# A change to a kernel

A Trainium2 kernel in raw Bass. Each change is traced through the code before it is run; then its result is given, and at the end why.

## The inputs

From the reference program:

~~~python
kernel_name = 'mk_audio_tower_d1_tok_audfeat1024_r4_abd26c'
~~~

The reference program's inputs, by name, type and shape:

~~~text
x: float32 [16, 2048, 64]
L0_tok_W: float32 [1024, 256]
L0_tok_b: float32 [256]
L0_tok_gamma: float32 [1024]
L0_tok_beta: float32 [1024]
L0_attn_W_q: float32 [512, 256]
L0_attn_W_k: float32 [512, 256]
L0_attn_W_v: float32 [256, 256]
L0_attn_W_alpha_w: float32 [512, 256]
L0_attn_W_alpha_b: float32 [512]
L0_attn_W_o: float32 [256, 256]
L0_ffn_w_red: float32 [256, 16]
L0_ffn_wg: float32 [8, 16]
L0_ffn_W1: float32 [8, 256, 512]
L0_ffn_b1: float32 [8, 512]
L0_ffn_W2: float32 [8, 512, 256]
L0_ffn_b2: float32 [8, 256]
~~~

## The kernel

This version passes the check below. Parts that the changes do not touch are left out, as marked.

~~~python
from contextlib import ExitStack
import numpy as np
import concourse.bass as bass
from concourse import mybir
F32 = mybir.dt.float32
F16 = mybir.dt.float16
I32 = mybir.dt.int32
U32 = mybir.dt.uint32
ALU = mybir.AluOpType
ACT = mybir.ActivationFunctionType
AX = mybir.AxisListType.X
P = 128
B, L, DIN = 16, 2048, 64
# ... lines 14 to 19 left out
D = 256
DC = D // P
HEADS, DH = 8, 64
HD = HEADS * DH
E, FF = 8, 512
FC = FF // P
TILES = 2 * B
PAIRS = B // 2
CH = 32
NCH = 2 * P // CH
CT = P // CH
ROWC = D + 2
ROWT = ROWC + E
MIXC = D + E
SLOTS = (B * NTOK + E * (P - 1)) // P
RING = 6
ROUNDS, REST = divmod(SLOTS, RING)
LN_EPS = 1e-5
V_EPS = 1e-8
NEG = -1.0e30
OUT_OF_RANGE = 1 << 20
ROUND = 1.5 * 2 ** 23
WS = 64.0
XS = 32.0
# ... lines 44 to 50 stand in the diff
    def begin(self, n):
        self.base, self.done = n * self.per, 0
    def step(self, instruction):
        instruction.then_inc(self.sem, 1)
        self.done += 1
    def settle(self, hold=lambda engine, value: value):
        self.engine.wait_ge(self.sem, hold(self.engine, self.base + self.done))
    def end(self):
        assert self.done == self.per, (self.done, self.per)
def build(nc, x, tok_W, tok_b, tok_gamma, tok_beta, W_q, W_k, W_v, W_aw, W_ab, W_o,
          w_red, wg, W1, b1, W2, b2, out):
    with ExitStack() as ctx:
        def sb(name, shape, dt=F32):
            return ctx.enter_context(nc.sbuf_tensor(name, shape, dt))
        def sem(name):
            return ctx.enter_context(nc.semaphore(name))
        token_rows = nc.dram_tensor("token_rows", [B, NTOK, ROWC], F32, kind="Internal").ap()
# ... lines 68 to 70 left out
        banks = ctx.enter_context(nc.psum_tensor("banks", [P, 8, 512], F32))
        rows = sb("rows", [P, TILES, ROWT])
        vo = sb("vo", [P, TILES, MIXC])
        w1h = sb("w1h", [P, E * DC, FF], F16)
        w1l = sb("w1l", [P, E * DC, FF], F16)
# ... lines 76 to 79 left out
        wrg = sb("wrg", [P, DC, E])
        ident = sb("ident", [P, P])
        ones = sb("ones", [P, P])
        before = sb("before", [P, P])
# ... lines 84 to 98 left out
        early = sb("early", [P, 6272])
        wtok_h = early[:, 0:1024].bitcast(F16).rearrange("p (k d) -> p k d", k=KC)
        wtok_l = early[:, 1024:2048].bitcast(F16).rearrange("p (k d) -> p k d", k=KC)
        gT_h = early[:, 2048:2562].bitcast(F16).rearrange("p (k g) -> p k g", k=KG)
        gT_l = early[:, 2562:3076].bitcast(F16).rearrange("p (k g) -> p k g", k=KG)
        xg = early[:, 3076:4100].rearrange("p (j r) -> p j r", j=2)
        q_sb = early[:, 4100:4612]
        qk = early[:, 4612:5124]
        al = early[:, 5124:5636]
        sp = early[:, 5636:6148]
        beta_wide = early[:, 4100:5124].rearrange("p (k m) -> p k m", k=KC)
        proj = sb("proj", [P, 3072])
        wqka_h = proj[:, 0:1536].bitcast(F16).rearrange("p (c o) -> p c o", c=DC)
        wqka_l = proj[:, 1536:3072].bitcast(F16).rearrange("p (c o) -> p c o", c=DC)
        wv_h = sb("wv_h", [P, DC, D], F16)
        wv_l = sb("wv_l", [P, DC, D], F16)
        wo_h = sb("wo_h", [P, DC, MIXC], F16)
        wo_l = sb("wo_l", [P, DC, MIXC], F16)
        xn = sb("xn", [P, 2, D])
        xnT_h = sb("xnT_h", [P, DC, 2 * P], F16)
        xnT_l = sb("xnT_l", [P, DC, 2 * P], F16)
        u = sb("u", [P, DC, 2 * P])
        vT_h = sb("vT_h", [P, DC, 2 * P], F16)
        vT_l = sb("vT_l", [P, DC, 2 * P], F16)
        bias_in = early[0:2 * E, 5124:5124 + FF + D]
# ... lines 124 to 134 left out
        stage1 = sb("stage1", [P, 512])
        stage2 = sb("stage2", [P, 512])
        gam_raw = sb("gam_raw", [P, PATCH])
        bet_raw = sb("bet_raw", [P, PATCH])
        gam = sb("gam", [P, KC])
        bet = sb("bet", [P, KC])
        late = {}
        at = 0
        for name, cols in (("bT", 256), ("aT", 256), ("m", 257), ("ea", 256), ("eb", 256), ("r", 257), ("lam", 256)):
            late[name] = proj[:, at:at + cols]
            at += cols
        lam_slots = proj[:, at:at + NCH * SPAN].rearrange("p (c s) -> p c s", c=NCH)
        lam_tile = early[:, 0:4 * HEADS * SPAN].rearrange("p (k f) -> p k f", k=4)
        lam_head = early[:, 4 * HEADS * SPAN:4 * HEADS * SPAN + 2 * P]
        resp = sb("resp", [P, HEADS + 1, SPAN])
        wsum = sb("wsum", [P, 2, CH])
# ... lines 151 to 157 stand in the diff
        def over(cols):
            nonlocal at
            at += cols
            assert at <= TILES * MIXC
            return flat[:, at - cols:at]
        lg = over(256).rearrange("p (t e) -> p t e", e=E)
        oh = over(256).rearrange("p (t e) -> p t e", e=E)
        t8 = over(256).rearrange("p (t e) -> p t e", e=E)
        tot = over(256).rearrange("p (t e) -> p t e", e=E)
        cum = over(256).rearrange("p (t e) -> p t e", e=E)
        cmp8 = over(SLOTS * E).rearrange("p (i e) -> p i e", e=E)
        rt = over(32 * 4)
        mx, mw, sumexp, posf = (rt[:, 32 * i:32 * i + 32] for i in range(4))
        r8 = over(8 * 4)
        ntile, tend, tstart, _ = (r8[:, 8 * i:8 * i + 8] for i in range(4))
        slotf = over(SLOTS)
# ... lines 174 to 177 left out
        in_slot = early[:, 4096:4096 + TILES * SLOTS // 2].bitcast(F16).rearrange("p (t i) -> p t i", t=TILES)
        carried = early[:, 1536:1536 + 2 * TILES * SLOTS].bitcast(F16).rearrange("p (t v i) -> p t v i", t=TILES, v=4)
        at_place = proj[:, 0:TILES * P // 2].bitcast(F16).rearrange("p (t j) -> p t j", t=TILES)
# ... lines 181 to 187 left out
        xr = over(RING * ROWC).rearrange("p (w c) -> p w c", w=RING)
        xnD = over(D)
        xh = over(D // 2).bitcast(F16).rearrange("p (c t) -> p c t", c=DC)
        xl = over(D // 2).bitcast(F16).rearrange("p (c t) -> p c t", c=DC)
# ... lines 192 to 195 left out
        valid = sb("valid", [P, TILES])
        zeros = sb("zeros", [P, TILES])
        pad_pos = sb("pad_pos", [P, TILES])
# ... lines 199 to 204 left out
        id_parts = sb("id_parts", [P, 2, TILES], F16)
        wred_sb = sb("wred_sb", [P, DC, 16])
        wg_sb = sb("wg_sb", [E, 16])
        wg_sq = sb("wg_sq", [E, 16])
        wg_norm = sb("wg_norm", [E, 2])
        tok_b_wide = lst[:, 0:D]
        raw = flat[:, 0:16 * D].rearrange("p (o c) -> p o c", c=D)
        wraw = flat[:, 4096:6144].rearrange("p (k d) -> p k d", k=KC)
        gamma_wide = flat[:, 6144:7168].rearrange("p (k m) -> p k m", k=KC)
        wfull = rows[:].rearrange("p t c -> p (t c)")[:, 4096:6144].rearrange("p (k d) -> p k d", k=KC)
        router_T = wbd[0:16].rearrange("p k m -> p (k m)")[:, 0:D + E]
        names = """consts consts2 const_steps_p wload raw_in_0 raw_in_1 raw_in_2 raw_in_3 raw_in_4 misc_in bias_in tok_b_in factors_in tok_w_in wsplit_hi wsplit_lo
            factors_done gamma_wide_ready beta_wide_ready bias_ready colsum_ready wfull_ready tokw_hi tokw_lo tok_bias_done
            router_in router_norm router_root router_steps router_prep router_t router_centre router_weights router_mm router_done out_mm out_hi out_lo
            x_in xt_ready xt_hi xt_evac gst_done gst_moved gst_steps patch_steps patch_ready patch_root tok_done h_done ln_steps var_ready rstd_ready xn_ready
            xnt_ready xhi_done xlo_done q_ready k_ready al_ready q_copied qk_done al_copied act_steps
            ln_done sp_steps sp_done vt_ready u_steps u_done vh_done vl_done vo_ready vo_copied
# ... lines 222 to 228 stand in the diff
        s = {n: sem(n) for n in names}
        def bank(i, n=512):
            return banks[:, i, 0:n]
        def apart(engine, value):
            if not isinstance(value, int):
                value = engine.snap(engine.to_reg(value))
            engine.wait_ge(s["consts"], 1)
            return value
        block = ctx.enter_context(nc.Block())
        @block.sync
        def _(sp_):
            def load_raw(m, w):
                rows_ = 4 if m < 3 else 2
                at = 4 * m if m < 3 else 12 + 2 * (m - 3)
                sp_.dma_start(raw[:, at:at + rows_, :], w.rearrange("(o p) c -> p o c", p=P)).then_inc(s[f"raw_in_{m}"], 16)
            def load_x(b):
                if not (isinstance(b, int) and b == 0):
# ... lines 246 to 252 left out
            def load_expert_part(n):
                if not (isinstance(n, int) and n == 0):
# ... lines 255 to 268 left out
            sp_.dma_start(alpha_bias[:], W_ab.partition_broadcast(P)).then_inc(s["misc_in"], 16)
# ... lines 270 to 277 left out
            with sp_.Fori(3, B) as b:
# ... lines 279 to 295 left out
            def load_head_decays(p, first=False):
                if not first:
                    sp_.wait_ge(s["q_done"], p)
                for half in range(2):
                    sp_.dma_start(lam_head[64 * half:64 * half + 64, :],
                                  lam_by_head.rearrange("(b h) t -> b h t", h=HEADS)[2 * p + half]
                                  .unsqueeze(0).to_broadcast([NCH, HEADS, 2 * P])).then_inc(s["lam_head_in"], 16)
# ... lines 303 to 305 left out
            with sp_.Fori(1, PAIRS) as p:
# ... lines 307 to 310 left out
        def _(pe):
            mm, tr = nc.tensor.matmul, nc.tensor.transpose
            pe.wait_ge(s["consts"], 1)
            def keep_busy(n):
                for _ in range(n):
                    mm(bank(6), w1h[:, 0, 0:P], w1h[:, 0, :], start=True, stop=True)
            def column_sums():
                pe.wait_ge(s["gamma_wide_ready"], 1)
                pe.wait_ge(s["tok_w_in"], 32)
                for k in range(KC):
                    last = mm(bank(4, D), gamma_wide[:, k, :], wraw[:, k, :], start=(k == 0), stop=(k == KC - 1))
                last.then_inc(s["colsum_ready"], 1)
            def beta_row():
                pe.wait_ge(s["beta_wide_ready"], 1)
                for k in range(KC):
                    last = mm(bank(1, D), beta_wide[:, k, :], wraw[:, k, :], start=(k == 0), stop=(k == KC - 1))
                last.then_inc(s["bias_ready"], 1)
            def turn_weights(n):
                if n >= 3:
                    pe.wait_ge(s["wsplit_lo"], n - 2)
                if n < 6:
                    m, c = n // 2, n % 2
                    pe.wait_ge(s[f"raw_in_{m}"], 16)
                    for o in range(4):
                        last = tr(bank(5 + n % 3)[:, o * P:o * P + P], raw[:, 4 * m + o, c * P:c * P + P], ident[:])
                else:
                    m = n - 6
                    pe.wait_ge(s[f"raw_in_{3 + m}"], 16)
                    for c in range(DC):
                        for o in range(2):
                            last = tr(bank(5 + n % 3)[:, c * D + o * P:c * D + o * P + P],
                                      raw[:, 12 + 2 * m + o, c * P:c * P + P], ident[:])
                last.then_inc(s["wload"], 1)
            def transpose_router():
                pe.wait_ge(s["wfull_ready"], KC)
                pe.wait_ge(s["router_prep"], 1)
                for c in range(DC):
                    tr(banks[0:16, 4, c * P:c * P + P], wred_sb[:, c, :], ident[:])
                tr(banks[0:16, 4, D:D + E], wg_sb[:, :], ident[0:E, 0:E]).then_inc(s["router_t"], 1)
            def multiply_router():
                pe.wait_ge(s["router_weights"], 2)
                for c in range(DC):
                    last = mm(banks[:, 4, c * E:c * E + E], router_T[:, c * P:c * P + P], router_T[:, D:D + E],
                              start=True, stop=True)
                last.then_inc(s["router_mm"], 1)
            def multiply_out():
                pe.wait_ge(s["raw_in_4"], 16)
                pe.wait_ge(s["router_done"], 1)
                for o in range(DC):
                    for c in range(DC):
                        last = mm(banks[:, 4, o * E:o * E + E], raw[:, 14 + c, o * P:o * P + P], wrg[:, c, :],
                                  start=(c == 0), stop=(c == DC - 1))
                last.then_inc(s["out_mm"], 1)
            def transpose_x(b, j):
                if j == 0:
                    pe.wait_ge(s["x_in"], 16 * (b + 1))
                if not (isinstance(b, int) and b == 0 and j == 0):
                    pe.wait_ge(s["xt_evac"], 2 * b + j)
                for k in range(KG):
                    last = tr(bank(0)[:, k * P:k * P + P], xg[:, j, k * P:k * P + P], ident[:])
                last.then_inc(s["xt_ready"], 1)
            def tokenise(b, j):
                if j == 0:
                    pe.wait_ge(s["xt_evac"], 2 * b + 2)
                if not (isinstance(b, int) and b == 0):
                    pe.wait_ge(s["h_done"], 2 * b + j - 1)
                for half in range(2):
                    for k in range(KG):
                        if isinstance(b, int) and b == 0 and j == 0:
                            pe.wait_ge(s["tokw_lo"], KG * half + k + 1)
                        at = j * P + half
                        for x_, w in ((gT_h, wtok_h), (gT_h, wtok_l), (gT_l, wtok_h)):
                            last = mm(bank(2 + j, D), x_[:, k, at:at + P], w[:, KG * half + k, :],
# ... lines 384 to 386 left out
            def transpose_xn(b):
                if not (isinstance(b, int) and b == 0):
                    pe.wait_ge(s["xlo_done"], b)
                for j in range(2):
                    pe.wait_ge(s["xn_ready"], 2 * b + j + 1)
                    for c in range(DC):
                        last = tr(bank(1)[:, c * D + j * P:c * D + j * P + P], xn[:, j, c * P:c * P + P], ident[:])
                last.then_inc(s["xnt_ready"], 1)
            def three(dst, pairs):
                n = 3 * len(pairs)
                i = 0
                for lh, ll, rh, rl in pairs:
                    for a, c in ((lh, rh), (lh, rl), (ll, rh)):
                        last = mm(dst, a, c, start=(i == 0), stop=(i == n - 1))
                        i += 1
                return last
            def project(b, j, first=False, between=None):
                if j == 0:
                    pe.wait_ge(s["xlo_done"], b + 1)
                for m in ((1, 2, 0), (2, 0, 1))[j]:
                    rdy, free = (("q_ready", "q_copied"), ("k_ready", "qk_done"), ("al_ready", "al_copied"))[m]
# ... lines 408 to 413 left out
                    three(bank(4 + m), [(xnT_h[:, c, j * P:j * P + P], xnT_l[:, c, j * P:j * P + P],
                                         wqka_h[:, c, m * HD:m * HD + HD], wqka_l[:, c, m * HD:m * HD + HD])
                                        for c in range(DC)]).then_inc(s[rdy], 1)
            def project_v(b, first=False):
                if not first:
                    pe.wait_ge(s["u_done"], b)
                for o in range(DC):
                    last = three(bank(7)[:, o * D:o * D + D],
                                 [(wv_h[:, c, o * P:o * P + P], wv_l[:, c, o * P:o * P + P], xnT_h[:, c, :], xnT_l[:, c, :])
                                  for c in range(DC)])
                last.then_inc(s["vt_ready"], 1)
            def project_out(b):
                pe.wait_ge(s["vl_done"], b + 1)
                pe.wait_ge(s["q_copied"], 2 * b + 2)
                for j in range(2):
                    last = three(bank((4, 7)[j], MIXC),
                                 [(vT_h[:, c, j * P:j * P + P], vT_l[:, c, j * P:j * P + P], wo_h[:, c, :], wo_l[:, c, :])
                                  for c in range(DC)])
                last.then_inc(s["vo_ready"], 1)
            def step(b, first=False, ahead=2):
                if ahead >= 1:
# ... lines 435 to 441 left out
                if ahead >= 2:
                    transpose_x(b + 2, 0)
                project(b, 1, first, lambda: transpose_x(b + 2, 1) if ahead >= 2 else None)
                project_v(b, first)
                if ahead >= 1:
# ... lines 447 to 455 left out
            turn_weights(2)
            tokenise(0, 1)
            multiply_router()
            turn_weights(3)
            transpose_x(1, 0)
            for n in range(4, 7):
                turn_weights(n)
            multiply_out()
            transpose_x(1, 1)
            turn_weights(7)
            pe.wait_ge(s["wsplit_lo"], 8)
            pe.wait_ge(s["out_hi"], 1)
            pe.wait_ge(s["out_lo"], 1)
            step(0, first=True)
            with pe.Fori(1, B - 2) as b:
# ... lines 471 to 497 stand in the diff
            for k, src in enumerate((bsum, asum)):
# ... lines 499 to 509 stand in the diff
                pe.wait_ge(s["ends_ready"], apart(pe, 4 * p + k + 1))
                if k == 0 and not (isinstance(p, int) and p == 0):
                    pe.wait_ge(s["l_copied"], p)
                last = mm(bank(4, MIXC), ends[:, k, :], vo[:, 4 * p + k, :], start=(k == 0), stop=(k == 3))
                if k == 3:
                    last.then_inc(s["l_ready"], 1)
            def mix(p, k):
                t = 4 * p + k
                b2_, j = k // 2, k % 2
                if not (isinstance(p, int) and t < 2):
# ... lines 520 to 525 stand in the diff
                mm(bank(2 + k % 2, MIXC), qst[64 * b2_:64 * b2_ + 64, j * P:j * P + P], lst[64 * b2_:64 * b2_ + 64, :],
# ... lines 527 to 547 stand in the diff
            mm(bank(1, 256), ones[:], ohf, start=True, stop=True).then_inc(s["counts"], 1)
            pe.wait_ge(s["ids_ready"], 1)
            for q in range(4):
                pe.wait_ge(s["places_ready"], q + 1)
                for t in range(8 * q, 8 * q + 8):
                    last = mm(banks[:, 5, 0:4 * SLOTS], at_place[:, t, :], carried[:, t, :, :].rearrange("p v i -> p (v i)"),
                              start=(t == 0), stop=(t == TILES - 1))
            last.then_inc(s["found_ready"], 1)
            def transpose_rows(i):
                pe.wait_ge(s["xd_ready"], i + 1)
                if not (isinstance(i, int) and i == 0):
                    pe.wait_ge(s["xdl_done"], i)
                for c in range(DC):
                    last = tr(bank(2)[:, c * P:c * P + P], xnD[:, c * P:c * P + P], ident[:])
                last.then_inc(s["xdt_ready"], 1)
            def expert_of(i):
                return pe.value_load(sloti[0:1, bass.ds(i, 1)], min_val=0, max_val=E - 1)
            def up(i, e):
                pe.wait_ge(s["xdl_done"], i + 1)
                if not (isinstance(i, int) and i == 0):
                    pe.wait_ge(s["gelu_done"], i)
                for c in range(DC):
                    for x_, w in ((xh, w1h), (xh, w1l), (xl, w1h)):
                        mm(bank(0), x_[:, c, :], w[:, bass.ds(e * DC + c, 1), :].rearrange("p a b -> p (a b)"),
                           start=(c == 0 and w is w1h and x_ is xh), stop=False)
                mm(bank(0), pick_expert[:, bass.ds(e, 1), :].rearrange("p a b -> p (a b)"), bias_hl[:, 0:FF],
                   start=False, stop=True).then_inc(s["m1_ready"], 1)
            def transpose_gelu(i, w):
                pe.wait_ge(s["gelu_done"], i + 1)
                if not (isinstance(i, int) and i < 2):
                    pe.wait_ge(s["g_done"], i - 1)
                for f in range(FC):
                    last = tr(bank(4 + w)[:, f * P:f * P + P], gel[:, f * P:f * P + P], ident[:])
                last.then_inc(s["gt_ready"], 1)
            def down(i, w, e):
                pe.wait_ge(s["g_done"], i + 1)
                if not (isinstance(i, int) and i == 0):
                    pe.wait_ge(s["y_steps"], i)
                for f in range(FC):
                    for a, w_ in ((gh, w2h), (gh, w2l), (gl, w2h)):
                        mm(bank(3, D), a[:, w, f, :], w_[:, bass.ds(e * FC + f, 1), :].rearrange("p a b -> p (a b)"),
                           start=(f == 0 and w_ is w2h and a is gh), stop=False)
                mm(bank(3, D), pick_expert[:, bass.ds(e, 1), :].rearrange("p a b -> p (a b)"), bias_hl[:, FF:FF + D],
# ... lines 591 to 611 left out
            with pe.Fori(1, ROUNDS) as g:
# ... lines 613 to 618 left out
        def _(act):
            af = nc.scalar.activation
# ... lines 621 to 627 left out
            def weights_hi(n):
# ... lines 629 to 633 left out
                else:
                    dst = (wv_h[:], wo_h[:, :, 0:D])[n - 6]
                    src = src.rearrange("p (c o) -> p c o", c=DC)
                af(dst, src, ACT.Copy, scale=WS).then_inc(s["wsplit_hi"], 1)
            def out_weights_hi():
                act.wait_ge(s["out_mm"], 1)
                af(wo_h[:, :, D:MIXC], banks[:, 4, 0:DC * E].rearrange("p (c e) -> p c e", c=DC), ACT.Copy,
                   scale=WS).then_inc(s["out_hi"], 1)
            def token_weights_hi(k):
                act.wait_ge(s["wfull_ready"], k + 1)
                af(wtok_h[:, k, :], wfull[:, k, :], ACT.Copy).then_inc(s["tokw_hi"], 1)
            steps = Steps(act, s["act_steps"], 2)
            def keep_xT(b, j):
                act.wait_ge(s["xt_ready"], 2 * b + j + 1)
                if not (isinstance(b, int) and b == 0):
                    act.wait_ge(s["tok_done"], 2 * b)
                af(gT_h[:, :, j * P:j * P + P], bank(0).rearrange("p (k g) -> p k g", k=KG), ACT.Copy,
                   scale=XS).then_inc(s["xt_hi"], 1)
            def split_xn(b):
                act.wait_ge(s["xnt_ready"], b + 1)
                if not (isinstance(b, int) and b == 0):
                    act.wait_ge(s["vt_ready"], b)
                af(xnT_h[:].rearrange("p c t -> p (c t)"), bank(1), ACT.Copy).then_inc(s["xhi_done"], 1)
            def copy_q(b, j, first=False):
                act.wait_ge(s["q_ready"], 2 * b + j + 1)
                if not (first and j == 0):
                    act.wait_ge(s["qk_done"], 2 * b + j)
                af(q_sb, bank(4), ACT.Copy).then_inc(s["q_copied"], 1)
            def log_part(b, j, first=False):
                t = 2 * b + j
                steps.begin(t)
                act.wait_ge(s["al_copied"], t + 1)
                if not (first and j == 0):
                    act.wait_ge(s["sp_done"], t)
                steps.step(af(sp, al, ACT.Abs))
                steps.settle()
                steps.step(af(sp, sp, ACT.Exp, scale=-1.0))
                steps.settle()
                steps.end()
                af(sp, sp, ACT.Ln, bias=one_col[:]).then_inc(s["ln_done"], 1)
            def split_v(b):
                act.wait_ge(s["u_done"], b + 1)
                if not (isinstance(b, int) and b == 0):
                    act.wait_ge(s["vo_ready"], b)
                af(vT_h[:].rearrange("p c t -> p (c t)"), u[:].rearrange("p c t -> p (c t)"), ACT.Identity,
                   bias=minus_veps[:]).then_inc(s["vh_done"], 1)
            def keep_vo(b):
                act.wait_ge(s["vo_ready"], b + 1)
                if isinstance(b, int) and b == 0:
                    act.wait_ge(s["wsplit_lo"], 8)
                for j in range(2):
                    af(vo[:, bass.ds(2 * b + j, 1), :].rearrange("p t d -> p (t d)"), bank((4, 7)[j], MIXC), ACT.Copy,
                       scale=1.0 / WS).then_inc(s["vo_copied"], 1)
            def split_expert(n):
                act.wait_ge(s["w_in"], 32 * n + 32)
                af(w1h[:, n, :], stage1[:], ACT.Copy).then_inc(s["w_hi"], 1)
                af(w2h[:, bass.ds(2 * n, 2), :].rearrange("p q d -> p (q d)"), stage2[:], ACT.Copy).then_inc(s["w_hi"], 1)
            def step(b, first=False, ahead=2):
# ... lines 692 to 696 left out
                if ahead >= 2:
# ... lines 698 to 700 left out
                if ahead >= 2:
                    keep_xT(b + 2, 1)
                log_part(b, 1)
                if ahead >= 1:
# ... lines 705 to 709 left out
            keep_xT(0, 1)
            for k in range(KC):
                token_weights_hi(k)
            for n in range(4):
                weights_hi(n)
            keep_xT(1, 0)
            for n in range(4, 7):
                weights_hi(n)
            out_weights_hi()
            keep_xT(1, 1)
            weights_hi(7)
            act.wait_ge(s["bias_in"], 16 * 4)
            af(bias_hi, bias_in, ACT.Copy).then_inc(s["bias_split"], 1)
            split_xn(0)
            step(0, first=True)
            with act.Fori(1, B - 2) as b:
# ... lines 726 to 750 stand in the diff
                act.wait_ge(s["l_ready"], p + 1)
# ... lines 752 to 772 stand in the diff
            af(t8.rearrange("p t e -> p (t e)"), t8.rearrange("p t e -> p (t e)"), ACT.Exp).then_inc(s["r_exp"], 1)
            act.preload_act_table_set("gelu_and_others")
            def split_rows(i):
                act.wait_ge(s["xdt_ready"], i + 1)
                if not (isinstance(i, int) and i == 0):
                    act.wait_ge(s["m1_ready"], i)
                af(xh.rearrange("p c t -> p (c t)"), bank(2, D), ACT.Copy).then_inc(s["xdh_done"], 1)
            def gelu(i):
                act.wait_ge(s["m1_ready"], i + 1)
                if not (isinstance(i, int) and i == 0):
                    act.wait_ge(s["gt_ready"], i)
                af(gel, bank(0), ACT.Gelu).then_inc(s["gelu_done"], 1)
            def split_gelu(i, w):
                act.wait_ge(s["gt_ready"], i + 1)
                if not (isinstance(i, int) and i < 2):
                    act.wait_ge(s["m2_ready"], i - 1)
                af(gh[:, w].rearrange("p f t -> p (f t)"), bank(4 + w), ACT.Copy).then_inc(s["gh_done"], 1)
# ... lines 790 to 799 left out
            with act.Fori(1, ROUNDS) as g:
# ... lines 801 to 804 left out
        def _(dve):
# ... lines 806 to 811 left out
            def weights_lo(n):
# ... lines 813 to 818 left out
                src = bank(5 + n % 3) if n < 6 else bank(5 + n % 3).rearrange("p (c o) -> p c o", c=DC)
                stt(lo, src, WS, hi, ALU.mult, ALU.subtract).then_inc(s["wsplit_lo"], 1)
            def out_weights_lo():
                dve.wait_ge(s["out_hi"], 1)
                stt(wo_l[:, :, D:MIXC], banks[:, 4, 0:DC * E].rearrange("p (c e) -> p c e", c=DC), WS, wo_h[:, :, D:MIXC],
# ... lines 824 to 863 left out
            def router_turned():
                dve.wait_ge(s["router_t"], 1)
                copy(router_T[:, D:D + E], banks[0:16, 4, D:D + E]).then_inc(s["router_weights"], 1)
                nc.vector.bn_stats(sm[0:16, 0:6], banks[0:16, 4, 0:D]).then_inc(s["router_centre"], 1)
# ... lines 868 to 870 left out
                ts(router_T[:, 0:D], banks[0:16, 4, 0:D], sm[0:16, 6:7], None,
                   ALU.subtract).then_inc(s["router_weights"], 1)
            def router_weights():
                dve.wait_ge(s["router_mm"], 1)
                copy(wrg[:].rearrange("p c e -> p (c e)"), banks[:, 4, 0:DC * E]).then_inc(s["router_done"], 1)
# ... lines 876 to 885 left out
            def group_aggregates(b):
                if not (isinstance(b, int) and b == 0):
# ... lines 888 to 907 left out
            def patch_variance(b):
                if not (isinstance(b, int) and b == 0):
# ... lines 910 to 913 left out
            def hidden(b, j):
# ... lines 915 to 918 left out
                stt(rows[:, bass.ds(t, 1), 2:ROWC].rearrange("p a b -> p (a b)"), bank(2 + j, D), patch_rstd[:, j:j + 1],
                    tok_bias[:], ALU.mult, ALU.add).then_inc(s["h_done"], 1)
            def hidden_stats(b, j):
# ... lines 922 to 924 left out
                dve.wait_ge(s["h_done"], apart(dve, t + 1))
                lsteps.step(nc.vector.bn_stats(lst6[:, j], rows[:, bass.ds(t, 1), 2:ROWC].rearrange("p a b -> p (a b)")))
# ... lines 927 to 934 left out
            def hidden_normal(b, j):
                t = 2 * b + j
                dve.wait_ge(s["rstd_ready"], t + 1)
                if not (isinstance(b, int) and b == 0):
                    dve.wait_ge(s["xnt_ready"], b)
                ts(xn[:, j, :], rows[:, bass.ds(t, 1), 2:ROWC].rearrange("p a b -> p (a b)"), ln_stats[:, j, 0:1],
# ... lines 941 to 945 left out
            def split_xn(b):
                dve.wait_ge(s["xhi_done"], b + 1)
                if not (isinstance(b, int) and b == 0):
# ... lines 949 to 951 left out
            def gate_b_products(b, j):
# ... lines 953 to 955 left out
                stt(qk, bank(5), DH ** -0.5 / (WS * WS), q_sb, ALU.mult, ALU.mult).then_inc(s["qk_done"], 1)
            def gate_b(b, j):
                dve.wait_ge(s["qk_done"], 2 * b + j + 1)
                reduce(bsum[:, j, bass.ds(b * HEADS, HEADS)], qk.rearrange("p (h d) -> p h d", h=HEADS), AX, ALU.add)
            def alpha(b, j, first=False):
# ... lines 961 to 964 left out
                stt(al, bank(6), 1.0 / WS, alpha_bias[:], ALU.mult, ALU.add).then_inc(s["al_copied"], 1)
            def gate_a_terms(b, j):
# ... lines 967 to 969 left out
                dve.wait_ge(s["al_copied"], t + 1)
# ... lines 971 to 977 left out
            def guard_v(b):
                usteps.begin(b)
                dve.wait_ge(s["vt_ready"], b + 1)
                if not (isinstance(b, int) and b == 0):
# ... lines 982 to 985 left out
                stt(flat_u, bank(7), 1.0 / WS, flat_u, ALU.mult, ALU.add).then_inc(s["u_done"], 1)
            def split_v(b):
                dve.wait_ge(s["vh_done"], b + 1)
                dve.wait_ge(s["u_done"], b + 1)
                if not (isinstance(b, int) and b == 0):
# ... lines 991 to 993 left out
            def step(b, first=False, ahead=2):
# ... lines 995 to 997 left out
                if ahead >= 1:
# ... lines 999 to 1001 left out
                if ahead >= 1:
# ... lines 1003 to 1005 left out
                if ahead >= 1:
                    hidden_aggregates(0)
                if ahead >= 2:
                    group_sums(b + 2, 0)
                if ahead >= 1:
                    hidden_variance(0)
                if ahead >= 2:
                    group_sums(b + 2, 1)
                if ahead >= 1:
                    hidden(b + 1, 1)
                if ahead >= 2:
                    group_aggregates(b + 2)
                if ahead >= 1:
# ... lines 1019 to 1022 left out
                if ahead >= 1:
                    hidden_variance(1)
                if ahead >= 2:
                    patch_sums(b + 2)
                gate_b_products(b, 0)
                if ahead >= 2:
                    patch_parts()
                    split_xT(b + 2, 0)
                if ahead >= 1:
                    hidden_normal(b + 1, 1)
                gate_b(b, 0)
                if ahead >= 2:
                    patch_square()
                gate_a_terms(b, 0)
                if ahead >= 2:
# ... lines 1038 to 1040 left out
                if ahead >= 2:
                    split_xT(b + 2, 1)
                gate_b_products(b, 1)
                if ahead >= 1:
# ... lines 1045 to 1073 left out
            router_weights()
            weights_lo(3)
            hidden_aggregates(1)
            hidden_normal(0, 0)
            hidden_variance(1)
            split_xT(1, 0)
            weights_lo(4)
            hidden_normal(0, 1)
            weights_lo(5)
            patch_sums(1)
            weights_lo(6)
            patch_parts()
            out_weights_lo()
            split_xT(1, 1)
            patch_square()
            weights_lo(7)
# ... lines 1090 to 1095 stand in the diff
                step(b)
            step(B - 2, ahead=1)
            step(B - 1, ahead=0)
            gate_b(B - 1, 1)
            gate_a_terms(B - 1, 1)
            gate_a_sum(B - 1, 1)
            T = 2 * P
            gate = Steps(dve, s["gate_steps"], 10)
            gate.begin(0)
            dve.wait_ge(s["ba_ready"], 1)
            dve.wait_ge(s["tok_done"], TILES)
            dve.wait_ge(s["al_ready"], TILES)
            gate.step(copy(late["bT"], bank(0, T)))
            gate.step(ts(late["aT"], bank(1, T), -1.0, None, ALU.mult))
            gate.step(nc.vector.memset(late["m"][:, 0:1], NEG))
            gate.step(nc.vector.memset(late["r"][:, 0:1], 0.0))
# ... lines 1112 to 1132 left out
            class Chunk:
                def __init__(self, p, k):
                    self.p, self.k, self.t = p, k, 4 * p + k
                def scan(self):
                    if not (isinstance(self.t, int) and self.t == 0):
# ... lines 1138 to 1141 left out
                def sum_heads(self):
                    dve.wait_ge(s["lam_used"], self.t + 1)
                    if not (isinstance(self.t, int) and self.t < 2):
# ... lines 1145 to 1147 left out
                def keep_ends(self):
                    k = self.k
                    col = 64 * (k // 2) + CH * (k % 2)
                    end = resp[:, 0:HEADS, CH:SPAN].rearrange("p h s -> p (h s)")
                    stt(ends[:, k, col:col + CH].rearrange("p (c h) -> p c h", c=CT), repeated(end, [P, CT, HEADS]),
                        last_row[:], mask4[:], ALU.add, ALU.mult).then_inc(s["ends_ready"], 1)
# ... lines 1154 to 1157 left out
            def head_decays(p):
                dve.wait_ge(s["lam_head_in"], 32 * p + 32)
                scan(qst[:], head_state_in[:], lam_head, 0.0, ALU.add, ALU.mult).then_inc(s["q_done"], 1)
            def slot(p, k, left):
# ... lines 1162 to 1166 left out
                row = rows[:, bass.ds(t, 1), :].rearrange("p a b -> p (a b)")
# ... lines 1168 to 1170 left out
                dve.wait_ge(s["out_ready"], t + 1)
                tt(row[:, 2:ROWT], bank(2 + k % 2, MIXC), row[:, 2:ROWT], ALU.add).then_inc(s["h2_done"], 1)
                if left >= 4 and k == 3:
                    head_decays(p + 1)
                if coming:
                    coming.sum_heads()
                dve.wait_ge(s["h2_done"], apart(dve, t + 1))
                hsteps.step(nc.vector.bn_stats(lst6[:, 0], row[:, 2:ROWC]))
                if coming:
                    coming.keep_ends()
                hsteps.settle(apart)
                hsteps.step(nc.vector.bn_aggr(stats, lst6[:, 0]))
                if left >= 4:
                    Chunk(p + 1, k).spread()
                hsteps.settle()
                hsteps.step(tt(row[:, 0:2], stats, add_eps[:], ALU.add))
                hsteps.end()
            def pair(p, left=TILES):
# ... lines 1189 to 1195 stand in the diff
                chunk.sum_heads()
                if t == 4:
                    dve.wait_ge(s["l_ready"], 1)
                chunk.keep_ends()
                if t < 4:
                    chunk.spread()
                if t == 3:
                    head_decays(0)
            pair(0)
            with dve.Fori(1, PAIRS - 2) as p:
                pair(p)
            pair(PAIRS - 2, left=7)
            pair(PAIRS - 1, left=3)
            T8 = [P, TILES, E]
            r = Steps(dve, s["r_steps"], 45)
            r.begin(0)
            dve.wait_ge(s["rstd2_ready"], TILES)
            tt(lg, rows[:, :, ROWC:ROWT], rows[:, :, 1:2].to_broadcast(T8), ALU.mult).then_inc(s["lg_scaled"], 1)
            dve.wait_ge(s["lg_scaled"], 1)
# ... lines 1215 to 1235 left out
            r.step(copy(tot.rearrange("p t e -> p (t e)"), bank(1, TILES * E)))
# ... lines 1237 to 1242 left out
            r.step(tt(over_thr, wide(cum[:, TILES - 1, :], [P, E, 32]), repeated(thr[:], [P, E, 32]), ALU.is_gt))
# ... lines 1244 to 1252 left out
            r.step(tt(flat8, bank(0, TILES * E), flat8, ALU.add))
# ... lines 1254 to 1271 left out
            TS = [P, TILES, SLOTS]
# ... lines 1273 to 1288 left out
            r.step(copy(found.rearrange("p v i -> p (v i)"), banks[:, 5, 0:4 * SLOTS]))
# ... lines 1290 to 1304 left out
            def norm_rows(i, w, g):
                dve.wait_ge(s[f"row_in_{w}"], 16 * g + 16)
                if not (isinstance(i, int) and i == 0):
                    dve.wait_ge(s["xdt_ready"], i)
                ts(xnD, xr[:, w, 2:ROWC], xr[:, w, 0:1], xr[:, w, 1:2], ALU.subtract,
                   ALU.mult).then_inc(s["xd_ready"], 1)
            def split_rows(i):
                dve.wait_ge(s["xdh_done"], i + 1)
                if not (isinstance(i, int) and i == 0):
# ... lines 1314 to 1316 left out
            def split_gelu(i, w):
                dve.wait_ge(s["gh_done"], i + 1)
                if not (isinstance(i, int) and i < 2):
# ... lines 1320 to 1322 left out
            def finish(i, w, g):
                dve.wait_ge(s["m2_ready"], i + 1)
                if not (isinstance(i, int) and i < RING):
                    dve.wait_ge(s[f"y_out_{w}"], 16 * g)
                stt(yo[:, w, :], bank(3, D), slot_score[:, bass.ds(i, 1)], xr[:, w, 2:ROWC], ALU.mult,
# ... lines 1328 to 1344 left out
            with dve.Fori(1, ROUNDS) as g:
# ... lines 1346 to 1351 left out
        def _(pool):
# ... lines 1353 to 1356 left out
            def clear(ap, value=0.0):
                made.step(g.memset(ap, value))
# ... lines 1359 to 1363 left out
            clear(ident[:])
            select(ident[:], [[-1, P]], 0, 1, NE, 1.0)
            clear(ones[:], 1.0)
            clear(minus_half[:], -0.5)
            clear(add_eps[:, 0:1])
            clear(add_eps[:, 1:2], LN_EPS)
            clear(plus_half[:], 0.5)
            clear(minus_veps[:], -V_EPS)
            clear(minus_low[:])
            select(minus_low[:], [[0, 1]], E - 1, -1, GE, -1.0)
            made.settle()
            g.memset(one_col[:], 1.0).then_inc(s["consts"], 1)
            def patch_root(b):
                pool.wait_ge(s["patch_ready"], b + 1)
                ptt(patch_rstd, patch_var, minus_half[:], ALU.pow).then_inc(s["patch_root"], 1)
            def root(b, j):
                pool.wait_ge(s["var_ready"], 2 * b + j + 1)
                ptt(ln_root[:, j, 1:2], ln_root[:, j, 0:1], minus_half[:, 0:1], ALU.pow).then_inc(s["rstd_ready"], 1)
            for ap in (chunk_mask, mask4, last_row, decay_in, resp, zeros, pad_pos,
                       head_state_in, wsum, pick_expert, ends):
                clear(ap[:])
            for ap in (before, valid):
                clear(ap[:], 1.0)
            for e in range(E):
                clear(rank_w[:, e:e + 1], float(E - e))
            select(before[:], [[1, P]], -1, -1, GE, 0.0)
            for half in range(2):
                select(pick_expert[:], [[-1, E], [0, P]], -E * half, 1, NE, 1.0)
            made.settle()
            pool.wait_ge(s["router_norm"], 1)
            ptt(wg_norm[:, 1:2], wg_norm[:, 0:1], plus_half[:], ALU.pow).then_inc(s["router_root"], 1)
            patch_root(0)
            for k in range(KC):
                pool.wait_ge(s["tokw_hi"], k + 1)
                ptt(wtok_l[:, k, :], wfull[:, k, :], wtok_h[:, k, :], ALU.subtract).then_inc(s["tokw_lo"], 1)
            root(0, 0)
            root(0, 1)
            for q in range(CT):
                quad = slice(CH * q, CH * q + CH)
                clear(chunk_mask[quad, q, :], 1.0)
                clear(mask4[quad, q, :], 1.0)
                select(last_row[quad, :], [[0, 1]], -(CH - 1), 1, NE, 1.0)
                select(decay_in[quad], [[0, HEADS], [-1, SPAN]], 1, 1, NE, -1.0)
                select(decay_in[quad], [[0, HEADS], [-1, SPAN]], 2, 1, NE, 1.0)
                select(resp[quad, HEADS, :], [[-1, SPAN]], 1, 1, NE, float(HEADS))
            def expert_lo(n):
                pool.wait_ge(s["w_hi"], apart(pool, 2 * n + 1))
                ptt(w1l[:, n, :], stage1[:], w1h[:, n, :], ALU.subtract).then_inc(s["w_lo"], 1)
                pool.wait_ge(s["w_hi"], apart(pool, 2 * n + 2))
                two = lambda w: w[:, bass.ds(2 * n, 2), :].rearrange("p q d -> p (q d)")
# ... lines 1414 to 1419 stand in the diff
                select(half, [[-HEADS, NCH - 1]], 0, 1, GE, 0.0)
                select(half, [[HEADS, NCH - 1]], HEADS - 1, -1, GE, 0.0)
            select(valid[:], [[0, B], [1, 2]], -P, 1, NE, 0.0)
            select(pad_pos[:], [[0, B], [1, 2]], -P, 1, NE, float(OUT_OF_RANGE))
            made.step(g.iota(ii[:, 0:32], pattern=[[P, 32]], base=0, channel_multiplier=0))
            made.settle()
            made.step(g.tensor_copy(thr[:], ii[:, 0:32]))
            made.settle()
            made.step(g.iota(ii[:, 0:SLOTS], pattern=[[1, SLOTS]], base=0, channel_multiplier=0))
            made.settle()
            made.step(g.tensor_copy(slot_no[:], ii[:, 0:SLOTS]))
            made.settle()
            made.step(g.tensor_copy(slot_no16[:], ii[:, 0:SLOTS]))
            made.settle()
            made.step(g.iota(ii[:, 0:P], pattern=[[1, P]], base=0, channel_multiplier=0))
# ... lines 1435 to 1437 left out
            for half, (pattern, base, cm) in enumerate((([[4, B], [2, 2]], 0, 0), ([[-1, B], [0, 2]], 1, 1))):
                made.settle()
                made.step(g.iota(ii[:, 0:TILES], pattern=pattern, base=base, channel_multiplier=cm))
                made.settle()
                last = g.tensor_copy(id_parts[:, half], ii[:, 0:TILES])
# ... lines 1443 to 1446 left out
            with pool.Fori(0, B - 2) as b:
# ... lines 1448 to 1455 left out
            def root2(t):
                pool.wait_ge(s["h2_steps"], 3 * t + 3)
                var = rows[:, bass.ds(t, 1), 1:2].rearrange("p a b -> p (a b)")
                ptt(var, var, minus_half[:, 0:1], ALU.pow).then_inc(s["rstd2_ready"], 1)
            with pool.Fori(0, TILES // 2) as h:
                root2(2 * h)
                root2(2 * h + 1)
            TS = [P, TILES, SLOTS]
# ... lines 1464 to 1479 left out
            with pool.Fori(0, ROUNDS - 1) as g_:
# ... lines 1481 to 1507 left out
~~~

## The check

Each version is built for the chip and then run in the instruction-level simulator with its race detector on. The run must end, and the outputs must be finite and agree with the reference within bounds. A version can fail by a data race, a semaphore race, a deadlock, NaN or inf, wrong values, a read of memory that it has not written, or a refusal by the build. The simulator fills memory that was never written with NaN and refuses most reads of bytes that still belong to an earlier tile.

## Change 1, to the kernel above

~~~diff
--- before.py
+++ after.py
@@ -44,7 +44,7 @@
 TOK_S2 = (XS * WS) ** 2
 SPAN = CH + 1
 EVEN = 112
-GATE_FILL = 4
+GATE_FILL = 6
 class Steps:
     def __init__(self, engine, sem, per):
         self.engine, self.sem, self.per = engine, sem, per
@@ -151,7 +151,7 @@
         wbd = sb("wbd", [P, 4, P])
         ends = sb("ends", [P, 4, P])
         qst = sb("qst", [P, 2 * P])
-        hT = early[:, 1536:3584].rearrange("p (w f) -> p w f", w=4)
+        hT = early[:, 1536:2560].rearrange("p (w f) -> p w f", w=4)
         lst = sb("lst", [P, MIXC])
         flat = vo[:].rearrange("p t d -> p (t d)")
         at = 0
@@ -222,7 +222,7 @@
             w_in w_hi w_lo
             ba_ready gate_steps gate_exp gate_args lam_done lam_slots_done lam_out
             lam_in_0 lam_in_1 lam_in_2 lam_in_3 lam_used wsum_ready ends_ready es_ready l_ready l_copied out_ready h2_done h2_steps rstd2_ready
-            ht_ready ht_copied hg_ready hg_done lg_scaled lam_head_in q_done
+            ht_ready ht_copied lg_scaled lam_head_in q_done
             r_steps r_args r_exp oh_ready counts route_ready slot_ids_ready experts_ready in_slot_ready ids_ready places_ready found_ready table_in bias_split bias_done
             row_in_0 row_in_1 row_in_2 row_in_3 row_in_4 row_in_5 xd_ready xdt_ready xdh_done xdl_done m1_ready gelu_done gt_ready gh_done g_done
             m2_ready y_steps y_done y_out_0 y_out_1 y_out_2 y_out_3 y_out_4 y_out_5""".split()
@@ -471,27 +471,16 @@
                 step(b)
             step(B - 2, ahead=1)
             step(B - 1, ahead=0)
-            def transpose_h(h):
-                if h >= 2:
-                    pe.wait_ge(s["ht_copied"], h - 1)
-                for j in range(2):
-                    for c in range(DC):
-                        last = tr(bank(5 + h % 2)[:, j * D + c * P:j * D + c * P + P],
-                                  rows[:, 2 * h + j, 2 + c * P:2 + c * P + P], ident[:])
+            def transpose_h(t):
+                if t >= 2:
+                    pe.wait_ge(s["ht_copied"], t - 1)
+                for c in range(DC):
+                    last = tr(bank((5, 7)[t % 2])[:, c * P:c * P + P], rows[:, t, 2 + c * P:2 + c * P + P], ident[:])
                 last.then_inc(s["ht_ready"], 1)
-            def hidden_logits(h):
-                pe.wait_ge(s["ht_copied"], h + 1)
-                for j in range(2):
-                    t = 2 * h + j
-                    for c in range(DC):
-                        last = mm(banks[:, 2, t * E:t * E + E], hT[:, h % 4, j * D + c * P:j * D + c * P + P], wrg[:, c, :],
-                                  start=(c == 0), stop=(c == DC - 1))
-                last.then_inc(s["hg_ready"], 1)
-            pe.wait_ge(s["h_done"], TILES)
-            pe.wait_ge(s["qk_done"], TILES)
-            pe.wait_ge(s["al_copied"], TILES)
-            transpose_h(0)
-            transpose_h(1)
+            def hidden_logits(t):
+                pe.wait_ge(s["ht_copied"], t + 1)
+                for c in range(DC):
+                    mm(bank(2 + t % 2)[:, D:MIXC], hT[:, t % 4, c * P:c * P + P], wrg[:, c, :], start=False, stop=False)
             pe.wait_ge(s["sp_done"], TILES)
             pe.wait_ge(s["xt_evac"], TILES)
             pe.wait_ge(s["xlo_done"], B)
@@ -499,11 +488,10 @@
                 for j in range(2):
                     last = tr(banks[:, k, j * P:j * P + P], src[:, j, :], ident[:])
             last.then_inc(s["ba_ready"], 1)
-            for h in range(B):
-                hidden_logits(h)
-                if h + 2 < B:
-                    transpose_h(h + 2)
             project_out(B - 1)
+            pe.wait_ge(s["h_done"], TILES)
+            pe.wait_ge(s["u_done"], B)
+            transpose_h(0)
             with pe.Fori(0, GATE_FILL):
                 keep_busy(8)
             def chunk_end(p, k):
@@ -520,6 +508,7 @@
                     pe.wait_ge(s["h2_done"], t - 1)
                 pe.wait_ge(s["es_ready"], t + 1)
                 mm(bank(2 + k % 2, MIXC), wbd[:, k, :], vo[:, t, :], start=True, stop=False)
+                hidden_logits(t)
                 if k == 0:
                     pe.wait_ge(s["q_done"], p + 1)
                     pe.wait_ge(s["l_copied"], p + 1)
@@ -527,21 +516,20 @@
                    start=False, stop=True).then_inc(s["out_ready"], 1)
             def pair(p, ahead=True):
                 for k in range(4):
-                    keep_busy(2)
+                    keep_busy(1)
                     mix(p, k)
                     if ahead:
                         chunk_end(p + 1, k)
+                    if 4 * p + k + 2 < TILES:
+                        transpose_h(4 * p + k + 2)
             pe.wait_ge(s["consts2"], 1)
             pe.wait_ge(s["gate_steps"], 2)
             pe.wait_ge(s["vo_copied"], TILES)
-            pe.wait_ge(s["hg_done"], 1)
-            pe.wait_ge(s["u_done"], B)
+            transpose_h(1)
             for k in range(4):
                 chunk_end(0, k)
-            pair(0)
-            with pe.Fori(1, PAIRS - 1) as p:
-                pair(p)
-            pair(PAIRS - 1, ahead=False)
+            for p in range(PAIRS):
+                pair(p, ahead=p < PAIRS - 1)
             pe.wait_ge(s["oh_ready"], 1)
             ohf = oh.rearrange("p t e -> p (t e)")
             mm(bank(0, 256), before[:], ohf, start=True, stop=True)
@@ -726,25 +714,11 @@
                 step(b)
             step(B - 2, ahead=1)
             step(B - 1, ahead=0)
-            def keep_hT(h):
-                act.wait_ge(s["ht_ready"], h + 1)
-                if h >= 4:
-                    act.wait_ge(s["hg_ready"], h - 3)
-                af(hT[:, h % 4, :], bank(5 + h % 2), ACT.Copy).then_inc(s["ht_copied"], 1)
-            for h in range(4):
-                keep_hT(h)
             act.wait_ge(s["gate_args"], 1)
             af(late["ea"], late["ea"], ACT.Exp).then_inc(s["gate_exp"], 1)
             act.wait_ge(s["gate_args"], 2)
             af(late["eb"], late["eb"], ACT.Exp).then_inc(s["gate_exp"], 1)
-            keep_hT(4)
-            keep_hT(5)
             split_v(B - 1)
-            for h in range(6, B):
-                keep_hT(h)
-            act.wait_ge(s["hg_ready"], B)
-            af(rows[:, :, ROWC:ROWT], banks[:, 2, 0:TILES * E].rearrange("p (t e) -> p t e", e=E), ACT.Copy
-               ).then_inc(s["hg_done"], 1)
             keep_vo(B - 1)
             split_expert(B - 1)
             def keep_ends(p):
@@ -752,21 +726,42 @@
                 if not (isinstance(p, int) and p == 0):
                     act.wait_ge(s["out_ready"], 4 * p)
                 af(lst[:], bank(4, MIXC), ACT.Copy).then_inc(s["l_copied"], 1)
+            def keep_hT(t, w):
+                act.wait_ge(s["ht_ready"], t + 1)
+                if not (isinstance(t, int) and t < 4):
+                    act.wait_ge(s["out_ready"], t - 3)
+                af(hT[:, w, :], bank((5, 7)[w % 2], D), ACT.Copy).then_inc(s["ht_copied"], 1)
             def store_rows(b, j):
                 act.wait_ge(s["rstd2_ready"], 2 * b + j + 1)
                 for start, stop in ((0, P),) if j == 0 else ((0, EVEN), (EVEN, NTOK - P)):
                     act.dma_start(token_rows[b, j * P + start:j * P + stop],
                                   rows[start:stop, bass.ds(2 * b + j, 1), 0:ROWC].rearrange("p a b -> p (a b)")
                                   ).then_inc(s["table_in"], 16)
+            keep_hT(0, 0)
+            keep_hT(1, 1)
             keep_ends(0)
+            keep_hT(2, 2)
+            keep_hT(3, 3)
             store_rows(0, 0)
+            keep_hT(4, 0)
             store_rows(0, 1)
-            with act.Fori(1, PAIRS) as p:
+            with act.Fori(1, PAIRS - 1) as p:
+                keep_ends(p)
+                keep_hT(4 * p + 1, 1)
                 store_rows(2 * p - 1, 0)
-                keep_ends(p)
+                keep_hT(4 * p + 2, 2)
                 store_rows(2 * p - 1, 1)
+                keep_hT(4 * p + 3, 3)
                 store_rows(2 * p, 0)
+                keep_hT(4 * p + 4, 0)
                 store_rows(2 * p, 1)
+            keep_ends(PAIRS - 1)
+            for k in range(1, 4):
+                keep_hT(TILES - 4 + k, k)
+                if k < 3:
+                    store_rows(B - 3, k - 1)
+            store_rows(B - 2, 0)
+            store_rows(B - 2, 1)
             store_rows(B - 1, 0)
             store_rows(B - 1, 1)
             act.wait_ge(s["r_args"], 1)
@@ -1090,6 +1085,7 @@
             patch_variance(1)
             expert_biases_lo()
             dve.wait_ge(s["bias_done"], 1)
+            dve.wait_ge(s["misc_in"], 16)
             split_xn(0)
             step(0, first=True)
             with dve.Fori(1, B - 2) as b:
@@ -1189,7 +1185,6 @@
                 for k in range(4):
                     slot(p, k, left - k)
             dve.wait_ge(s["consts2"], 1)
-            dve.wait_ge(s["hg_done"], 1)
             for t in range(5):
                 chunk = Chunk(t // 4, t % 4)
                 chunk.scan()
@@ -1414,6 +1409,7 @@
                 ptt(two(w2l), stage2[:], two(w2h), ALU.subtract).then_inc(s["w_lo"], 1)
             made.settle()
             patch_root(1)
+            clear(rows[:, :, ROWC:ROWT])
             for q in range(2):
                 half = head_state_in[64 * q:64 * q + 64, CH::CH]
                 clear(half, 1.0)
~~~

### Trace

1. The hunks, in order.
- `GATE_FILL` goes 4 to 6: more dummy matmuls into bank 6.
- `hT` shrinks to `early[:, 1536:2560]`, four windows of 256.
- `hg_ready` and `hg_done` leave the name list.
- PE: `transpose_h` and `hidden_logits` work per tile, on banks 5/7 and on columns D:MIXC of bank 2/3. Waits on `qk_done` and `al_copied` go; `h_done` and `u_done` move. `mix` gains `hidden_logits(t)`, `pair` gains `transpose_h(t+2)`, and the PE pair loop is unrolled.
- ACT: the old `keep_hT` and the copy into `rows[:, :, ROWC:ROWT]` go; the new `keep_hT(t, w)` is interleaved with `store_rows`.
- DVE: a wait on `misc_in` 16 is added and the wait on `hg_done` goes.
- Pool: `clear(rows[:, :, ROWC:ROWT])` is added.

2. Removed names. Does any printed line still use `hg_ready` or `hg_done`? The PE wait, the DVE wait, both ACT waits and both increments are all deleted, so no printed user remains.

3. `hT` bytes. Columns 1536:2560 cover part of `wtok_l` (1024:2048) and of `gT_h` (2048:2562). The first writer is `keep_hT(0,0)`, after `ht_ready` 1. PE issues that transpose after `xt_evac` TILES and `h_done` TILES. `h_done` 32 follows the last tokenise matmuls, which read both buffers, and `xt_evac` 32 follows the split that reads `gT_h`. The range is a subset of the old one; `lam_tile` ends at 1056 and `lam_head` at 1312. `carried` shares these bytes but belongs to routing, after DVE's `rstd2_ready` TILES, when every `hidden_logits` has completed.

4. Banks 5 and 6 without the removed waits. Can `transpose_h(0)` overwrite bank 5 while `gate_b_products(B-1,1)` reads it? PE still waits `sp_done` 32. DVE runs `gate_b(B-1, 1)`, which waits `qk_done` 32, before `gate_a_sum(B-1, 1)`. The `sp_done` increment is in left-out lines, but `log_part` uses it as permission to overwrite `sp`, so it stands after the sum that reads `sp`. That orders bank 5. For bank 6, `log_part(15,1)` waits `al_copied` 32 before `ln_done`, which the sum needs; `keep_busy` is therefore ordered too.

5. Bank 7. `project_out(B-1)` writes banks 4 and 7, and ACT's `keep_vo` reads them. `transpose_h(0)` uses bank 5. `transpose_h(1)` uses bank 7 and stands after `pe.wait_ge(s["vo_copied"], TILES)`. Later, `transpose_h(t)` waits `ht_copied` t-1, so copy t-2 from the same bank is finished. ACT computes `(5,7)[w % 2]` with w = t mod 4, the same parity. No two engines meet in one bank here.

6. Accumulation in bank 2/3. The order is `wbd` matmul with start=True over all 264 columns, then two `hidden_logits` matmuls with start=False on columns 256:264, then the `qst` matmul with start=False. The Trainium skill's PSUM page says a matmul without the first flag adds where the written bit is set; the first matmul set it on those columns. Nothing else starts a group in that bank in between: `transpose_h` goes to 5/7, `chunk_end` to 4, `keep_busy` to 6. `tt(row[:, 2:ROWT], bank(...), row[:, 2:ROWT], ALU.add)` then adds the zeroed tail. The sum equals the old one: logits of h plus the mixed part.

7. The zeroed tail. Who writes `rows[:, :, 256+2:266]` before that read? Pool's new `clear`, followed by several `made.settle()` calls; DVE waits `consts2` before the first slot. The increment of `consts2` is left out, but every later printed settle covers the clear. `wfull` is columns 4096:6144 of the flat rows, tiles 15 to 23, so the clear lands in it. Its readers: ACT in `token_weights_hi`, awaited by Pool through `tokw_hi`; Pool's own `ptt`, whose `tokw_lo` PE awaits in `tokenise(0,0)`, and `root(0,0)` waits `var_ready` 1 downstream of that. `root(0,0)` precedes the clear. DVE's `hidden` writes 2:ROWC, disjoint columns.
Whether `made` has a fixed step count checked by `end()` is in left-out lines; it remains an open point about the build.

8. Rows read against rows updated. `transpose_h(t)` reads `rows[:, t, 2:258]`, which DVE updates only after `out_ready` t+1. PE issues the transpose before `mix(t)`, and the skill says matmuls complete in program order, so the update follows the read.

9. `hT` reuse. `keep_hT(t)` for t ≥ 4 waits `out_ready` t-3, meaning mix t-4 finished, the last reader of that window. `hidden_logits(t)` waits `ht_copied` t+1. Windows: prologue 0,1,2,3 then 4 into 0; loop 4p+1..4p+4 into 1,2,3,0; tail 29,30,31 into 1,2,3. All match `t % 4`.

10. Deadlock, start. ACT: `keep_hT(0)`, `keep_hT(1)` need ht_ready 2, given after `vo_copied`, which ACT issued before. `keep_ends(0)` needs l_ready 1 from `chunk_end(0,3)`, which does not depend on `ht_copied`. `mix(0,0)` needs ht_copied 1 and l_copied 1. `transpose_h(2)`, after `chunk_end(1,0)`, needs ends_ready 5, given by DVE in its prologue after l_ready 1. `keep_hT(3)` needs ht_ready 4, after `mix(0,1)` and ends_ready 6 from slot 0. `store_rows(0,0)` needs rstd2 1 from slot 0, already free of ACT.

11. Deadlock, middle, p = 3. `keep_ends(3)`: l_ready 4, after `chunk_end(3,3)`, issued after `mix(11)`, needing ht_copied 12: copy 11 was in trip 2. `mix(12)` needs ht_copied 13: copy 12 closes trip 2. `keep_hT(13)` needs ht_ready 14, issued after `mix(11)`. `store_rows(5,0)` waits rstd2 11, slot 10. `store_rows(6,0)` waits 13, slot 12, needing out_ready 13. `keep_hT(16)` needs ht_ready 17, after `mix(14)`, needing ht_copied 15, earlier in the trip. `store_rows(6,1)` waits slot 13. No cycle.

12. Deadlock, end. Trip p = 6 copies 28 and stores batch 12. Then `keep_ends(7)`, copies 29, 30, 31 with `store_rows(13, 0)` and `(13, 1)`, then 14 and 15. Every row tile is stored once, so `table_in` keeps its total. PE's last transpose is 31, at p=7, k=1.

13. `misc_in` 16. The printed `alpha_bias` load raises it by 16. Other increments would be in left-out lines; if this load is the only one, 16 is its full count, and the wait only adds order.

14. Operands. `hT`, `wrg` and `ident` are fp32; `transpose_h` outputs 256 columns of one bank; ACT reads PSUM and writes SBUF; the Pool memset touches SBUF only. All legal.

15. Weighing. No printed line shows a race, a cycle or a wrong index. The riskiest new access is `transpose_h(0)` into bank 5 without the `qk_done` wait, closed by `pe.wait_ge(s["sp_done"], TILES)` behind `gate_b(B - 1, 1)`. The residual risk is the unseen `made` count and the builder's handling of the larger ACT loop. The forecast is that the version should pass.

Verdict before the run: it passes the check (chance of passing: 79 in 100).

### Result

The version passed the check. It also gave the right result on a Trainium2 chip.

## Why change 1 passed

A near version deadlocked:

~~~text
DeadlockException: Deadlock detected!
simulate(): machine quiescent with 12 timeline(s) still parked — deadlock:
  The program has branches, so an instruction said to be still to come may never run.
  Core 0: PL is stuck at I-5484 (EventSemaphore, just before kernel.py:1461): table_in (Sem215) is 720 and must be >= 768. Everything found on this core that adds to it has run; ACT I-3596 (DMACopy, kernel.py:737) is the last in program order.
  Core 0: SP is stuck at I-5656 (EventSemaphore): barrier_Pool_Activation_PE_DVE_SP_release (Sem97) is 0 and must be >= 1. PL I-5659 (EventSemaphore) would add 4, but comes 92 instructions after I-5484, where PL is stuck.
[cut]
~~~

From that version to this one:

~~~diff
--- before.py
+++ after.py
@@ -759,4 +759,6 @@
             for k in range(1, 4):
                 keep_hT(TILES - 4 + k, k)
+                if k < 3:
+                    store_rows(B - 3, k - 1)
             store_rows(B - 2, 0)
             store_rows(B - 2, 1)
@@ -1084,4 +1086,5 @@
             expert_biases_lo()
             dve.wait_ge(s["bias_done"], 1)
+            dve.wait_ge(s["misc_in"], 16)
             split_xn(0)
             step(0, first=True)
@@ -1372,5 +1375,4 @@
                 pool.wait_ge(s["var_ready"], 2 * b + j + 1)
                 ptt(ln_root[:, j, 1:2], ln_root[:, j, 0:1], minus_half[:, 0:1], ALU.pow).then_inc(s["rstd_ready"], 1)
-            clear(rows[:, :, ROWC:ROWT])
             for ap in (chunk_mask, mask4, last_row, decay_in, resp, zeros, pad_pos,
                        head_state_in, wsum, pick_expert, ends):
@@ -1408,4 +1410,5 @@
             made.settle()
             patch_root(1)
+            clear(rows[:, :, ROWC:ROWT])
             for q in range(2):
                 half = head_state_in[64 * q:64 * q + 64, CH::CH]
~~~

The place most easily broken is the row-table store count. `store_rows(b, j)` issues one DMA for j = 0 and two for j = 1, each adding 16 to `table_in`. A batch therefore gives 48, and 16 batches give 768, the value Pool waits for.

The old loop `act.Fori(1, PAIRS)` ran p = 1 to 7 and stored batches 1 to 14. The new loop `act.Fori(1, PAIRS - 1)` stops at p = 6, after batch 12. The tail must therefore store batches 13, 14 and 15.

Batch 13 comes from `store_rows(B - 3, k - 1)` under `if k < 3:`, with k = 1 and 2. The near version lacks those two lines. Three DMAs are missing, 768 - 48 = 720, and the message reads `table_in (Sem215) is 720 and must be >= 768`, with every found increment already run. Pool's wait could not end, and SP was parked behind Pool's barrier.

The deciding rule comes from the code and the message: a wait must be reachable by the increments actually issued. The rest of the pipeline holds because `keep_hT(t, w)` waits `out_ready` t-3 before it reuses a window, and each transpose waits `ht_copied` t-1 before it reuses its bank.

The trace in hindsight. The forecast was right. Step 12 decided it: it lists batch 13 in the tail and concludes that `table_in` keeps its total, though without the number. Recounted, batch 0 is stored before the loop, 1 to 12 inside it and 13 to 15 after it, which gives 768. Step 15 ranked the bank 5 access as riskiest, while the near run broke at the store tail. Step 4 leaned on the unseen `sp_done` increment, step 3 on the unseen `xt_evac` split, step 7 on the unseen `consts2` increment and `made` count, and step 13 on unseen `misc_in` loads. The pass settles the doubts about the `made` count and the builder's handling of the ACT loop.

To carry over. When a software-pipelined loop is shortened by a trip and its last trip is written out by hand, recount every increment the removed trip made, including those of work that lags the loop index, against the final wait.
